# A change to a kernel

A Trainium2 kernel in raw Bass. Each change is traced through the code before it is run; then its result is given, and at the end why.

## The inputs

From the reference program:

~~~python
kernel_name = 'mk_decoder_preln_d2_seqx_r8_d2a8e2'
~~~

The reference program's inputs, by name, type and shape:

~~~text
x: float32 [16, 128, 128]
ctx_512: float32 [16, 120, 64]
L0_attn_W_in: float32 [128, 512]
L0_attn_W_delta: float32 [256, 256]
L0_attn_b_delta: float32 [256]
L0_attn_W_B: float32 [256, 16]
L0_attn_W_C: float32 [256, 16]
L0_attn_A_log: float32 [256, 16]
L0_attn_D_param: float32 [256]
L0_attn_W_out: float32 [256, 128]
L0_xattn_Wq: float32 [128, 128]
L0_xattn_bq: float32 [128]
L0_xattn_Wk: float32 [64, 128]
L0_xattn_bk: float32 [128]
L0_xattn_Wv: float32 [64, 128]
L0_xattn_bv: float32 [128]
L0_ffn_w_router: float32 [128, 8]
L0_ffn_w1: float32 [8, 128, 256]
L0_ffn_w3: float32 [8, 128, 256]
L0_ffn_w2: float32 [8, 256, 128]
L0_ffn_sw1: float32 [128, 256]
L0_ffn_sw3: float32 [128, 256]
L0_ffn_sw2: float32 [256, 128]
L1_attn_omega: float32 [1, 1, 256]
L1_attn_Win: float32 [512, 128]
L1_attn_Wl: float32 [256, 256]
L1_attn_bl: float32 [256]
L1_attn_Wv: float32 [256, 256]
L1_attn_bv: float32 [256]
L1_attn_Wout: float32 [128, 256]
L1_xattn_Wq: float32 [128, 128]
L1_xattn_bq: float32 [128]
L1_xattn_Wk: float32 [64, 128]
L1_xattn_bk: float32 [128]
L1_xattn_Wv: float32 [64, 128]
L1_xattn_bv: float32 [128]
L1_xattn_Wo: float32 [128, 128]
L1_xattn_bo: float32 [128]
L1_ffn_gate_wi: float32 [128, 512]
L1_ffn_gate_bi: float32 [512]
L1_ffn_gate_wo: float32 [512, 128]
L1_ffn_gate_bo: float32 [128]
L1_ffn_exp_wi: float32 [8, 128, 512]
L1_ffn_exp_bi: float32 [8, 512]
L1_ffn_exp_wo: float32 [8, 512, 128]
L1_ffn_exp_bo: float32 [8, 128]
~~~

## The kernel

This version passes the check below. Parts that the changes do not touch are left out, as marked.

~~~python
import numpy as np
import concourse.bass as bass
from concourse import mybir
from contextlib import ExitStack
F32 = mybir.dt.float32
BF16 = mybir.dt.bfloat16
F32R = mybir.dt.float32r
ALU = mybir.AluOpType
ACT = mybir.ActivationFunctionType
AX = mybir.AxisListType
P = 128
B, T, D = 16, 128, 128
N = B * T
GB = 4
NG = B // GB
GT = GB * T
DI = 256
HI = DI // P
NS = 16
LK, DC = 120, 64
E = 8
H0 = 256
# ... lines 23 to 25 left out
NH, DK = 16, 8
HQ = 4
EPS = 1e-5
SELU_L = 1.0507009873554805
SELU_A = 1.6732632423543772
SELU_LA = SELU_L * SELU_A
NLN = 6
EB = 8
UR = 8
def decoder_program(nc, a, out):
    with ExitStack() as ctx:
        def sb(name, shape, dt=F32):
            return ctx.enter_context(nc.sbuf_tensor(name, shape, dt))
        def sem(name):
            return ctx.enter_context(nc.semaphore(name))
        ps = ctx.enter_context(nc.psum_tensor("ps", [P, 8, GT], F32))
        X = sb("X", [P, B, D])
        LN = sb("LN", [P, 2, N])
        xn = LN[:, 0, :].rearrange("p (b d) -> p b d", b=B)
        xnT = LN[:, 1, :]
        stats = sb("stats", [P, B, 6])
        mv = sb("mv", [P, B, 2])
        rstd = sb("rstd", [P, B])
        mhalf = sb("mhalf", [P, B])
        ident = sb("ident", [P, P])
        ones = sb("ones", [P, P])
        sel = sb("sel", [3 * 32, 32, P], BF16)
        bc3 = sb("bc3", [3 * 32, N], BF16)
        hmask = sb("hmask", [P, HQ])
        tri = sb("tri", [P, E, E])
# ... lines 56 to 84 left out
        with nc.sbuf_tensor("R", [P, 4, 2, 2 * GT], F32) as R:
            pass
        sb("over_R0", [P, 2, 2 * GT])
        xhl = sb("xhl", [P, 2, N], F32R)
        whl = sb("whl", [P, 2, 2, GT], F32R)
        with nc.sbuf_tensor("G", [P, 6, HI, N], F32) as G:
# ... lines 91 to 93 left out
        kz = sb("kz", [P, 2, 2, HQ * LK], F32R)
        ew1 = R[:, 0, :, :].rearrange("p s (w n) -> p s w n", w=2)
        S = {}
        for name in (
            "x_in0", "x_in1", "x_in2", "x_in3", "w_mamba", "w_ctx", "w_lru", "w_att", "w_gate", "w_e0a", "w_e0b", "w_e1a", "w_e1b", "out_sent",
            "const", "const_rest", "dve_step", "act_step", "pool_step",
            "ln_stats", "ln_xn", "ln_tr", "ln_xnT", "ln_lo", "w_upper", "w_split",
            "in_mm", "in_silu", "dl_mm", "dl_abs", "dl_exp", "dl_relu", "dl_ln", "dl_done", "bc_mm", "bc_split",
            "diag_ready", "b_bcast", "c_bcast", "decay_0", "decay", "b_copied", "drive", "scanned", "hc", "y_acc", "y_gated", "a_out", "a_res",
            "q_mm", "q_ev", "k_mm", "k_ev", "v_mm", "v_ev", "sc_mm", "sc_max", "sc_exp", "pt_mm", "pt_ev", "pv_mm", "pv_res",
            "rt_mm", "rt_sub", "rt_exp", "rt_cw", "up_mm", "silu0", "hid0", "down0", "res0",
            "xz_mm", "xz_ev", "l_mm", "l_ev", "v2_mm", "v2_ev", "lam_done", "z_silu", "sq_done", "vv_mm", "vv_read", "nb_done",
            "w_done", "dots_in", "vl_done", "r_dot", "r_s", "r_r", "r_acc", "r_g", "r_h", "r_lm", "g1_ready", "d_out", "d_res",
# ... lines 107 to 113 left out
            def __init__(self, eng, s):
                self.eng, self.s, self.n = eng, s, 0
            def __call__(self, ins):
                self.n += 1
                ins.then_inc(self.s, 1)
                self.eng.wait_ge(self.s, self.n)
        block = ctx.enter_context(nc.Block())
        SPLIT = (0, 2, 3, 5)
        PARTS = ((0, 0), (0, 1), (1, 0))
        ln_bank = lambda i, g: g + 4 * (i == 5)
        wslot = lambda n: (n + 1) % 2
        N_E0, N_WIN1, N_GATE, N_E1 = 1, E + 2, E + 3, E + 4
        gcols = lambda g: slice(g * GT, (g + 1) * GT)
        gb = lambda g: slice(g * GB, (g + 1) * GB)
        GBUF = lambda i: G[:, i, :, :]
# ... lines 129 to 162 left out
        def bank(i, n=1):
            return ps[:, i:i + n, :]
        @block.sync
        def _(sp):
            for g in range(NG):
                sp.dma_start(X[:, gb(g), :], a["x"].rearrange("b t d -> t b d")[:, gb(g), :]).then_inc(S[f"x_in{g}"], 16)
            half = lambda ap: ap.rearrange("(k p) n -> p k n", p=P)
            row = lambda ap: ap.rearrange("(o n) -> o n", o=1)
            tiles = lambda ap: ap.rearrange("p (m n) -> p m n", n=P)
            def load(s, pairs):
                for name, src in pairs:
                    sp.dma_start(w[name][:], src).then_inc(S[s], 16)
            load("w_mamba", (("W_in", tiles(a["W_in"])), ("W_delta", half(a["W_delta"])), ("b_delta", a["b_delta"]),
                             ("W_BC", half(a["W_BC"])), ("A_log", half(a["A_log"])), ("D_param", a["D_param"]),
                             ("W_out", half(a["W_out"])), ("omega", a["omega"])))
            load("w_ctx", (("ctxT", a["ctxT"]), ("Wq0", a["Wq0"]), ("bq0", a["bq0"]), ("Wk0", a["Wk0"]),
                           ("Wv0", a["Wv0"]), ("router0", a["router0"])))
            load("w_lru", (("Win1", tiles(a["Win1"])), ("Wl", half(a["Wl"])), ("bl", a["bl"]),
                           ("Wv", half(a["Wv"])), ("bv", a["bv"]), ("Wout1", half(a["Wout1"]))))
            load("w_att", (("Wq1", a["Wq1"]), ("bq1", a["bq1"]), ("Wk1", a["Wk1"]), ("Wv1", a["Wv1"]),
                           ("Wo1", a["Wo1"]), ("bo1", row(a["bo1"]))))
            load("w_gate", (("gate_wi", tiles(a["gate_wi"])), ("gate_bi", a["gate_bi"]),
                            ("gate_wo", half(a["gate_wo"])), ("gate_bo", row(a["gate_bo"])),
                            ("exp_bi", a["exp_bi"]), ("exp_bo", a["exp_bo"])))
            def expert0(slot, s, w1, w3, w2):
                sp.dma_start(ew0[:, slot, 0, :], w1).then_inc(S[s], 16)
                sp.dma_start(ew0[:, slot, 1, :], w3).then_inc(S[s], 16)
                sp.dma_start(ew0[:, slot, 2, :].rearrange("p (m n) -> p m n", m=M0), half(w2)).then_inc(S[s], 16)
            expert0(0, "w_e0a", a["w1"][0], a["w3"][0], a["w2"][0])
            expert0(1, "w_e0b", a["w1"][1], a["w3"][1], a["w2"][1])
            for e in range(2, E + 1):
                sp.wait_ge(S["down0"], NG * (e - 1))
                if e < E:
                    expert0(e % 2, "w_e0b" if e % 2 else "w_e0a", a["w1"][e], a["w3"][e], a["w2"][e])
                else:
                    expert0(0, "w_e0a", a["sw1"], a["sw3"], a["sw2"])
            def expert1(slot, s, e):
                sp.dma_start(ew1[:, slot, 0, :], a["exp_wi"][e]).then_inc(S[s], 16)
                sp.dma_start(ew1[:, slot, 1, :].rearrange("p (m n) -> p m n", m=M1), half(a["exp_wo"][e])).then_inc(S[s], 16)
            sp.wait_ge(S["y_gated"], NG)
            for e in range(E):
                if e >= 2:
                    sp.wait_ge(S["down1"], NG * (e - 1))
                expert1(e % 2, "w_e1b" if e % 2 else "w_e1a", e)
            for g in range(NG):
                sp.wait_ge(S["res1"], NG * (E - 1) + g + 1)
                sp.dma_start(out.rearrange("b t d -> t b d")[:, gb(g), :], X[:, gb(g), :]).then_inc(S["out_sent"], 16)
            sp.wait_ge(S["out_sent"], 16 * NG)
        @block.gpsimd
        def _(pool):
            step = Chain(pool, S["pool_step"])
            gp = nc.gpsimd
            def normalize(i, groups=range(NG)):
                for g in groups:
                    pool.wait_ge(S["ln_stats"], i * NG + g + 1)
                    if i >= 1:
                        pool.wait_ge(S["ln_tr"], (i - 1) * NG + g + 1)
                    step(gp.tensor_tensor(rstd[:, gb(g)], small[:, 0, gb(g)], mhalf[:, gb(g)], ALU.pow))
                    for b in range(g * GB, (g + 1) * GB):
                        ins = gp.tensor_scalar(xn[:, b, :], X[:, b, :], mv[:, b, 0:1], rstd[:, b:b + 1], ALU.subtract, ALU.mult)
                    ins.then_inc(S["ln_xn"], 1)
            def split(n, src):
                step(gp.tensor_copy(whl[:, wslot(n), 0], src))
                gp.tensor_tensor(whl[:, wslot(n), 1], src, whl[:, wslot(n), 0].bitcast(F32), ALU.subtract).then_inc(S["w_split"], 1)
            step(gp.memset(mhalf[:], -0.5))
            step(gp.memset(ident[:], 0.0))
            gp.affine_select(out=ident[:], in_=ident[:], compare_op=ALU.not_equal, fill=1.0, base=0,
                             pattern=[[-1, P]], channel_multiplier=1).then_inc(S["const"], 1)
            normalize(0)
            gp.memset(ones[:], 1.0)
            step(gp.memset(sel[:], 0.0))
            for k in range(3):
                part = sel[32 * k:32 * k + 32, :, :]
                step(gp.affine_select(out=part, in_=part, compare_op=ALU.not_equal, fill=1.0, base=0,
                                      pattern=[[-1, 32], [0, P]], channel_multiplier=1))
# ... lines 238 to 242 left out
            for r in range(P // 32):
# ... lines 244 to 246 left out
                step(gp.affine_select(out=part, in_=part, compare_op=ALU.is_ge, fill=0.0, base=DK - 1,
                                      pattern=[[DK, HQ]], channel_multiplier=-1))
            gp.memset(cw1[:], 0.0).then_inc(S["const_rest"], 1)
            for g in range(NG):
                pool.wait_ge(S["dl_done"], 2 * g + 2)
                for n in range(NS):
                    i, j = g * NS + n, n % 2
                    pool.wait_ge(S["b_copied"], i + 1)
                    if i >= 2:
                        pool.wait_ge(S["scanned"], i - 1)
                    gp.tensor_tensor(
                        dBu[:, j, :].rearrange("p (h n) -> p h n", h=HI), duT[:, :, gcols(g)],
                        Bsb[:, j:j + 1, :].broadcast_to([P, HI, GT]), ALU.mult).then_inc(S["drive"], 1)
            step(gp.memset(nones[:], -1.0))
            normalize(1)
            def split_e0(e):
                pool.wait_ge(S["w_e0b" if e % 2 else "w_e0a"], 48 * (e // 2 + 1))
                if e >= 2:
                    pool.wait_ge(S["up_mm"], M0 * NG * (e - 1))
                split(N_E0 + e, ew0[:, e % 2, 0:2].rearrange("p w n -> p (w n)"))
            split_e0(0)
            split_e0(1)
            normalize(2)
            for e in range(2, E + 1):
                split_e0(e)
            pool.wait_ge(S["w_lru"], 16 * 6)
            pool.wait_ge(S["up_mm"], M0 * NG * E)
            split(N_WIN1, w["Win1"][:].rearrange("p m n -> p (m n)"))
            normalize(3)
            tok = lambda buf, g: buf[:, :, gcols(g)].rearrange("p h (b t) -> p h b t", b=GB)
            for g in range(NG):
                for buf, src, ready in ((vb, nb, "vv_read"), (vw, ww, "w_done")):
                    pool.wait_ge(S[ready], g + 1)
                    if buf is vb:
                        pool.wait_ge(S["nb_done"], g + 1)
                    gp.memset(tok(buf, g)[:, :, :, 0:1], 0.0)
                    gp.tensor_tensor(tok(buf, g)[:, :, :, 1:T], tok(vv, g)[:, :, :, 1:T], tok(src, g)[:, :, :, 0:T - 1],
                                     ALU.mult).then_inc(S["dots_in"], 1)
            at = lambda buf, t: buf.rearrange("p h (b t) -> p h b t", b=B)[:, :, :, bass.ds(t, 1)].rearrange("p h b o -> p h (b o)")
            def add_drive(t, k):
                pool.wait_ge(S["r_lm"], t)
                gp.tensor_tensor(grec[:, k % 2], lm[:, (k - 1) % 2, 0], at(nb, t), ALU.subtract).then_inc(S["r_g"], 1)
            with pool.Fori(0, T - 2 * UR + 1, UR) as t0:
                for k in range(1, UR + 1):
                    add_drive(t0 + k, k)
            for t in range(T - UR + 1, T):
                add_drive(t, t % UR)
            pool.wait_ge(S["hk_ev"], NG)
            step(gp.tensor_copy(khl[:, 0].bitcast(F32R), k1T))
            gp.tensor_tensor(khl[:, 1].bitcast(F32R), k1T, khl[:, 0], ALU.subtract).then_inc(S["hk_split"], 1)
            pool.wait_ge(S["d_out"], NG)
            step(gp.memset(vz, 0.0))
            normalize(4)
            def keys(b):
                if b >= 2:
                    pool.wait_ge(S["hs_mm"], 2 * (b - 1))
                for i in range(2):
                    ins = gp.tensor_tensor(kz[:, b % 2, i, :].rearrange("p (j k) -> p j k", j=HQ),
                                           khl[:, i, b, :].unsqueeze(1).broadcast_to([P, HQ, LK]),
                                           hmask[:].unsqueeze(2).broadcast_to([P, HQ, LK]), ALU.mult)
                ins.then_inc(S["kz_ready"], 1)
            pool.wait_ge(S["hk_split"], 1)
            keys(0)
            pool.wait_ge(S["bo_ev"], 1)
            pool.wait_ge(S["ln_xn"], 5 * NG)
            gp.tensor_tensor(X[:], X[:], bo_b.unsqueeze(1).broadcast_to([P, B, D]), ALU.add).then_inc(S["bo_add"], 1)
            for b in range(B):
                if b + 1 < B:
                    keys(b + 1)
                if b >= 2:
                    pool.wait_ge(S["ho_mm"], b - 1)
                for j in range(HQ):
                    ins = gp.tensor_copy(vz[0:LK, b % 2, j].rearrange("p (r i d) -> p r i d", r=4, i=HQ)[:, :, j, :],
                                         v1S[0:LK, b, :].rearrange("p (r i d) -> p r i d", r=4, i=HQ)[:, :, j, :])
                ins.then_inc(S["vz_ready"], 1)
                for q in range(2):
                    hh = slice(8 * q, 8 * q + 8)
                    pool.wait_ge(S["hs_inv"], 2 * b + q + 1)
                    if b:
                        pool.wait_ge(S["ht_mm"], 2 * b - 1 + q)
                    if q == 0 and b % GB == GB - 2 and b > GB:
                        normalize(5, (b // GB - 1,))
                    gp.tensor_tensor(n1[:, hh, :], e1[:, hh, :], small[:, 3, hh].unsqueeze(2).broadcast_to([P, 8, LK]), ALU.mult)\
                        .then_inc(S["hs_norm"], 1)
            pool.wait_ge(S["w_gate"], 16 * 6)
            split(N_GATE, w["gate_wi"][:].rearrange("p m n -> p (m n)"))
            def split_e1(e):
                pool.wait_ge(S["w_e1b" if e % 2 else "w_e1a"], 32 * (e // 2 + 1))
                if e >= 2:
                    pool.wait_ge(S["up1_mm"], M1 * NG * (e - 1))
                elif e == 1:
                    pool.wait_ge(S["gu_mm"], M1 * NG)
                split(N_E1 + e, ew1[:, e % 2, 0])
            normalize(5, (NG - 1,))
            for e in range(E):
                split_e1(e)
        @block.scalar
        def _(act):
            sc = nc.scalar
            step = Chain(act, S["act_step"])
            def xnT_copy(i, groups=range(NG)):
                for g in groups:
                    act.wait_ge(S["ln_tr"], i * NG + g + 1)
                    src = bank(ln_bank(i, g))[:, 0, :]
                    if i == 2:
                        sc.copy(xnT[:, gcols(g)], src)
                    sc.copy((xhl[:, 0] if i in SPLIT else xnT)[:, gcols(g)], src).then_inc(S["ln_xnT"], 1)
            act.wait_ge(S["w_mamba"], 16 * 8)
            sc.copy(whl[:, wslot(0), 0], w["W_in"][:].rearrange("p m n -> p (m n)")).then_inc(S["w_upper"], 1)
            step(sc.activation(negA[:].rearrange("p h n -> p (h n)"), w["A_log"][:].rearrange("p h n -> p (h n)"), ACT.Exp))
            step(sc.mul(negA[:].rearrange("p h n -> p (h n)"), negA[:].rearrange("p h n -> p (h n)"), -1.0))
            step(sc.activation(coef[:, 1, :], w["omega"][:], ACT.Abs))
            step(sc.activation(coef[:, 1, :], coef[:, 1, :], ACT.Exp, scale=-1.0))
            sc.activation(coef[:, 1, :], coef[:, 1, :], ACT.Ln, bias=1.0).then_inc(S["omega_ln"], 1)
            xnT_copy(0, (0,))
            for g in range(NG):
                if g + 1 < NG:
                    xnT_copy(0, (g + 1,))
                for m in range(4):
                    act.wait_ge(S["in_mm"], 4 * g + m + 1)
                    dst = uT if m < HI else zT
                    sc.activation(dst[:, m % HI, gcols(g)], bank(4 + m)[:, 0, :], ACT.Silu).then_inc(S["in_silu"], 1)
            for g in range(NG):
                for m in range(HI):
                    act.wait_ge(S["dl_mm"], HI * g + m + 1)
                    sc.activation(tmpT[:, m, gcols(g)], bank(2 * (g % 2) + m)[:, 0, :], ACT.Abs,
                                  bias=w["b_delta"][:, m:m + 1]).then_inc(S["dl_abs"], 1)
                act.wait_ge(S["dl_abs"], HI * (g + 1))
                sc.activation(tmpT[:, :, gcols(g)], tmpT[:, :, gcols(g)], ACT.Exp, scale=-1.0).then_inc(S["dl_exp"], 1)
            for g in range(NG):
                act.wait_ge(S["dl_exp"], g + 1)
                sc.activation(tmpT[:, :, gcols(g)], tmpT[:, :, gcols(g)], ACT.Ln, bias=1.0).then_inc(S["dl_ln"], 1)
            def b_copy(i):
                act.wait_ge(S["b_bcast"], i + 1)
                if i >= 2:
                    act.wait_ge(S["drive"], i - 1)
                sc.copy(Bsb[:, i % 2, :], bank(4)[:, 0, :]).then_inc(S["b_copied"], 1)
            b_copy(0)
            for g in range(NG):
                act.wait_ge(S["dl_done"], 2 * g + 1)
                for n in range(NS):
# ... lines 388 to 392 left out
                    for m in range(HI):
                        sc.activation(
                            bank(2 * j + m)[:, 0, :].rearrange("p (b t) -> p b t", b=GB)[:, :, 1:T],
                            dT[:, m, gcols(g)].rearrange("p (b t) -> p b t", b=GB)[:, :, 1:T], ACT.Exp,
                            scale=negA[:, m, n:n + 1]).then_inc(S["decay"], 1)
            act.wait_ge(S["y_gated"], NG)
            for g in range(NG):
                act.wait_ge(S["k_mm"], g + 1)
                sc.copy(kT[:, gb(g), :], bank(4 + g)[:, 0, 0:GB * LK].rearrange("p (b k) -> p b k", b=GB)).then_inc(S["k_ev"], 1)
            for g in range(NG):
                act.wait_ge(S["v_mm"], g + 1)
                sc.copy(vS[0:LK, gb(g), :], bank(4 + g)[0:LK, 0, :].rearrange("p (b d) -> p b d", b=GB)).then_inc(S["v_ev"], 1)
            xnT_copy(1)
            for g in range(NG):
                act.wait_ge(S["q_mm"], g + 1)
                sc.activation(qT[:, gcols(g)], bank(4 + g)[:, 0, :], ACT.Identity, bias=w["bq0"][:, 0:1]).then_inc(S["q_ev"], 1)
            for g in range(NG):
                act.wait_ge(S["sc_max"], g + 1)
                for b in range(GB):
                    sc.activation(pr[:, g * GB + b, :], bank(g)[:, 0, b * LK:(b + 1) * LK], ACT.Exp,
                                  bias=small[:, 1, g * GB + b:g * GB + b + 1],
                                  accum_out=small[:, 2, g * GB + b:g * GB + b + 1]).then_inc(S["sc_exp"], 1)
            xnT_copy(2)
            for i in range((E + 1) * NG):
                for m in range(M0):
                    k = M0 * i + m
                    act.wait_ge(S["up_mm"], k + 1)
                    if i >= 2:
                        act.wait_ge(S["hid0"], k + 1 - 2 * M0)
                    sc.activation(sh[:, i % 2, m * GT:(m + 1) * GT], bank(m)[:, 0, :], ACT.Silu).then_inc(S["silu0"], 1)
                if i == 0:
                    act.wait_ge(S["rt_sub"], 1)
                    sc.activation(router[:, 1, :, :], router[:, 0, :, :], ACT.Exp).then_inc(S["rt_exp"], 1)
            xnT_copy(3)
            act.wait_ge(S["coef_done"], 1)
            def xz_copy(g):
                for m in range(4):
                    act.wait_ge(S["xz_mm"], 4 * g + m + 1)
                    sc.copy((xi if m < HI else z1)[:, m % HI, gcols(g)], bank(4 + m)[:, 0, :]).then_inc(S["xz_ev"], 1)
            xz_copy(0)
            for g in range(NG):
# ... lines 434 to 445 left out
            for g in range(NG):
                act.wait_ge(S["hk_mm"], g + 1)
                sc.copy(k1T[:, gb(g), :], bank(4 + g)[:, 0, 0:GB * LK].rearrange("p (b k) -> p b k", b=GB)).then_inc(S["hk_ev"], 1)
            for g in range(NG):
                act.wait_ge(S["hv_mm"], g + 1)
                act.wait_ge(S["g1_ready"], NG)
                sc.copy(v1S[0:LK, gb(g), :], bank(4 + g)[0:LK, 0, :].rearrange("p (b d) -> p b d", b=GB)).then_inc(S["hv_ev"], 1)
            act.wait_ge(S["bo_mm"], 1)
            sc.copy(bo_b, bank(4)[:, 0, 0:P]).then_inc(S["bo_ev"], 1)
            xnT_copy(4)
            for g in range(NG):
                act.wait_ge(S["hq_mm"], g + 1)
                sc.activation(qhl[:, 0, gcols(g)], bank(4 + g)[:, 0, :], ACT.Identity, bias=w["bq1"][:, 0:1]).then_inc(S["hq_ev"], 1)
            def head_out_copy(b):
                act.wait_ge(S["ho_mm"], b + 1)
                if b:
                    act.wait_ge(S["hw_mm"], b)
                for r in range(4):
                    rows = slice(32 * r, 32 * r + 32)
                    ins = sc.copy(oT[rows, :], bank(6)[rows, 0, r * T:(r + 1) * T])
                ins.then_inc(S["ho_ev"], 1)
            for b in range(-1, B):
                if b >= 1:
                    head_out_copy(b - 1)
                for q in range(2):
# ... lines 471 to 476 left out
                    if b + 1 < B:
                        c = b + 1
                        act.wait_ge(S["hs_sub"], 2 * c + q + 1)
                        if c:
                            act.wait_ge(S["hs_norm"], 2 * c - 1 + q)
                        sc.activation(e1[:, 8 * q:8 * q + 8, :], p1[:, 8 * q:8 * q + 8, :], ACT.Exp,
                                      scale=float(DK) ** -0.5).then_inc(S["hs_exp"], 1)
            head_out_copy(B - 1)
            xnT_copy(5)
            def selu(i, slot, banks, lin_bias, exp_bias, mm_s, act_s):
                for m in range(M1):
                    act.wait_ge(S[mm_s], M1 * i + m + 1)
                    sc.activation(G[:, 0, slot, m * GT:(m + 1) * GT], banks[:, m, :], ACT.Exp, bias=exp_bias[m])
                    sc.activation(G[:, 1, slot, m * GT:(m + 1) * GT], banks[:, m, :], ACT.Relu, bias=lin_bias[m],
                                  scale=SELU_L).then_inc(S[act_s], 1)
            act.wait_ge(S["coef_sp"], 1)
            for g in range(NG):
# ... lines 494 to 505 left out
        def _(dve):
            v = nc.vector
            step = Chain(dve, S["dve_step"])
            def ln_stats(i, g):
                bs = range(g * GB, (g + 1) * GB)
                for b in bs:
                    ins = v.bn_stats(stats[:, b, :], X[:, b, :])
                step(ins)
                for b in bs:
                    ins = v.bn_aggr(mv[:, b, :], stats[:, b, :])
                step(ins)
                v.tensor_scalar(small[:, 0, gb(g)], mv[:, gb(g), 1], EPS, None, ALU.add).then_inc(S["ln_stats"], 1)
            def ln_lower(i, g):
                dve.wait_ge(S["ln_xnT"], i * NG + g + 1)
                v.tensor_tensor(xhl[:, 1, gcols(g)], bank(ln_bank(i, g))[:, 0, :], xhl[:, 0, gcols(g)].bitcast(F32),
                                ALU.subtract).then_inc(S["ln_lo"], 1)
            def layer_norm(i, complete):
                for g in range(NG + 2):
                    if g < NG:
                        complete(g)
                        ln_stats(i, g)
                    if g >= 2 and i in SPLIT:
                        ln_lower(i, g - 2)
# ... lines 529 to 542 left out
            def x_ready(g):
                dve.wait_ge(S[f"x_in{g}"], 16)
                if g == NG - 1:
                    dve.wait_ge(S["w_upper"], 1)
                    v.tensor_tensor(whl[:, wslot(0), 1], w["W_in"][:].rearrange("p m n -> p (m n)"),
                                    whl[:, wslot(0), 0].bitcast(F32), ALU.subtract).then_inc(S["w_split"], 1)
            layer_norm(0, x_ready)
            dve.wait_ge(S["w_mamba"], 16 * 8)
            dve.wait_ge(S["const"], 1)
            for m in range(HI):
                v.tensor_scalar(diagD[:, m, :], ident[:], w["D_param"][:, m:m + 1], None, ALU.mult).then_inc(S["diag_ready"], 1)
            step(v.tensor_scalar(coef[:, 0, :], w["omega"][:], 0.0, None, ALU.max))
            dve.wait_ge(S["omega_ln"], 1)
            step(v.tensor_tensor(coef[:, 3, :], coef[:, 0, :], coef[:, 1, :], ALU.add))
            v.tensor_scalar(coef[:, 2, :], coef[:, 3, :], -8.0, None, ALU.mult).then_inc(S["coef_done"], 1)
            def bc_split(g):
                dve.wait_ge(S["bc_mm"], g + 1)
                psBC = bank(4 + g)[0:2 * NS, 0, :]
                rem = yT[0:2 * NS, 0, gcols(g)]
                mid = yT[0:2 * NS, 1, gcols(g)].bitcast(BF16)[:, 0:GT]
                step(v.tensor_copy(bc3[0:32, gcols(g)], psBC))
                step(v.tensor_tensor(rem, psBC, bc3[0:32, gcols(g)], ALU.subtract))
                step(v.tensor_copy(mid, rem))
                v.tensor_copy(bc3[32:64, gcols(g)], mid)
                v.tensor_tensor(bc3[64:96, gcols(g)], rem, mid, ALU.subtract).then_inc(S["bc_split"], 1)
            def relu_delta(g):
                for m in range(HI):
                    dve.wait_ge(S["dl_abs"], HI * g + m + 1)
                    v.tensor_scalar(dT[:, m, gcols(g)], bank(2 * (g % 2) + m)[:, 0, :], w["b_delta"][:, m:m + 1], 0.0,
                                    ALU.add, ALU.max).then_inc(S["dl_relu"], 1)
            def delta_and_drive(g):
                dve.wait_ge(S["dl_ln"], g + 1)
                dve.wait_ge(S["dl_relu"], HI * (g + 1))
                v.tensor_tensor(dT[:, :, gcols(g)], dT[:, :, gcols(g)], tmpT[:, :, gcols(g)], ALU.add).then_inc(S["dl_done"], 1)
                dve.wait_ge(S["dl_done"], 2 * g + 1)
                v.tensor_tensor(duT[:, :, gcols(g)], dT[:, :, gcols(g)], uT[:, :, gcols(g)], ALU.mult).then_inc(S["dl_done"], 1)
# ... lines 579 to 607 left out
            def add_out(done, res):
                def complete(g):
                    dve.wait_ge(S[done], g + 1)
                    v.tensor_tensor(X[:, gb(g), :], X[:, gb(g), :], bank(g)[:, 0, :].rearrange("p (b d) -> p b d", b=GB),
                                    ALU.add).then_inc(S[res], 1)
                    dve.wait_ge(S[res], g + 1)
                return complete
# ... lines 615 to 622 left out
            def add_attended(g):
                dve.wait_ge(S["sc_exp"], GB * (g + 1))
                step(v.reciprocal(small[:, 3, gb(g)], small[:, 2, gb(g)]))
                dve.wait_ge(S["pv_mm"], g + 1)
                for b in range(GB):
                    bi = g * GB + b
                    v.scalar_tensor_tensor(X[:, bi, :], bank(g)[:, 0, b * D:(b + 1) * D], small[:, 3, bi:bi + 1], X[:, bi, :],
                                           ALU.mult, ALU.add).then_inc(S["pv_res"], 1)
                dve.wait_ge(S["pv_res"], GB * (g + 1))
            layer_norm(2, add_attended)
            def choose_experts():
                dve.wait_ge(S["rt_mm"], 1)
                lg = bank(7)[:, 0, 0:B * E].rearrange("p (b e) -> p b e", b=B)
                step(v.tensor_reduce(small[:, 1, :], lg, AX.X, ALU.max))
                v.tensor_tensor(router[:, 0], lg, small[:, 1, :].unsqueeze(2).broadcast_to([P, B, E]), ALU.subtract)\
                    .then_inc(S["rt_sub"], 1)
                dve.wait_ge(S["rt_exp"], 1)
                choose(router[:, 1], cw0[:, :, 0:E]).then_inc(S["rt_cw"], 1)
                dve.wait_ge(S["rt_cw"], 1)
            def add_expert(i, cw, e, dn, rs):
                g = i % NG
                dve.wait_ge(S[dn], i + 1)
                for b in range(GB):
                    bi = g * GB + b
                    ins = v.scalar_tensor_tensor(X[:, bi, :], bank(4 + i % 2)[:, 0, b * D:(b + 1) * D], cw[:, bi, e:e + 1],
                                                 X[:, bi, :], ALU.mult, ALU.add)
                ins.then_inc(S[rs], 1)
# ... lines 650 to 670 left out
            def v_and_square(g):
                for m in range(HI):
                    dve.wait_ge(S["v2_mm"], HI * g + m + 1)
                    v.tensor_scalar(vv[:, m, gcols(g)], bank(2 - 2 * m)[:, 0, :], w["bv"][:, m:m + 1], None, ALU.add)\
                        .then_inc(S["v2_ev"], 1)
                dve.wait_ge(S["v2_ev"], HI * (g + 1))
                v.tensor_tensor(sq[:, :, gcols(g)], vv[:, :, gcols(g)], vv[:, :, gcols(g)], ALU.mult).then_inc(S["sq_done"], 1)
# ... lines 678 to 698 left out
            def to_next(t, k):
                src = lamvl.rearrange("p i h (b t) -> p i h b t", b=B)[:, :, :, :, bass.ds(t + 1, 1)]
                h = at(xi, t).unsqueeze(1).broadcast_to([P, 2, HI, B])
                return v.tensor_tensor(lm[:, k % 2], src.rearrange("p i h b o -> p i h (b o)"), h, ALU.mult)
# ... lines 703 to 735 left out
            def head_sums(b, q):
                hh = slice(8 * q, 8 * q + 8)
                dve.wait_ge(S["hs_exp"], 2 * b + q + 1)
                step(v.tensor_reduce(small[:, 2, hh], e1[:, hh, :], AX.X, ALU.add))
                if b:
                    dve.wait_ge(S["hs_norm"], 2 * b - 1 + q)
                v.reciprocal(small[:, 3, hh], small[:, 2, hh]).then_inc(S["hs_inv"], 1)
# ... lines 743 to 774 left out
            def selu_sum(i, slot, a_s, h_s):
                dve.wait_ge(S[a_s], M1 * (i + 1))
                step(v.tensor_scalar(G[:, 0, slot, :], G[:, 0, slot, :], 1.0, 1.0, ALU.min, ALU.subtract))
                v.scalar_tensor_tensor(G[:, 2, slot, :], G[:, 0, slot, :], SELU_LA, G[:, 1, slot, :], ALU.mult,
                                       ALU.add).then_inc(S[h_s], 1)
# ... lines 780 to 825 left out
        def _(pe):
            mm = nc.tensor.matmul
            def transpose_xn(i, g):
                pe.wait_ge(S["ln_xn"], i * NG + g + 1)
                for b in range(GB):
                    ins = nc.tensor.transpose(bank(ln_bank(i, g))[:, 0, b * T:(b + 1) * T], xn[:, g * GB + b, :], ident[:])
                ins.then_inc(S["ln_tr"], 1)
            def down(i, ks, lhs, rhs, o, width=D):
                for b in range(GB):
                    for k in range(ks):
                        ins = mm(bank(o)[:, 0, b * width:(b + 1) * width], lhs(k, b), rhs(k), start=k == 0, stop=k == ks - 1)
                return ins
            def up(out, n, m, g):
                for k, (i, j) in enumerate(PARTS):
                    ins = mm(out, whl[:, wslot(n), i, m * P:(m + 1) * P], xhl[:, j, gcols(g)], start=k == 0, stop=k == 2)
                return ins
# ... lines 842 to 871 left out
            def broadcast(bank_i, r, g, s):
                mm(bank(bank_i)[:, 0, :], sel[:, r, :], bc3[:, gcols(g)],
                   start=True, stop=True).then_inc(S[s], 1)
            def b_ahead(n, g, i):
                pe.wait_ge(S["b_copied"], i + 2)
                broadcast(4, n, g, "b_bcast")
            def c_row(n, g, i):
                pe.wait_ge(S["hc"], i)
                broadcast(5, n + NS, g, "c_bcast")
            def y_sum(i, j, last=False):
                pe.wait_ge(S["hc"], i + 1)
                for m in range(HI):
                    ins = mm(bank(6 + m)[:, 0, :], ident[:], hC[:, j, m * GT:(m + 1) * GT], start=False, stop=last,
                             skip_group_check=True)
                ins.then_inc(S["y_acc"], 1)
# ... lines 887 to 974 left out
            pe.wait_ge(S["w_lru"], 16 * 6)
            pe.wait_ge(S["w_split"], N_WIN1 + 1)
            def xz(g):
                pe.wait_ge(S["ln_lo"], 2 * NG + g + 1)
                if g == 0:
                    pe.wait_ge(S["res0"], (E + 1) * NG)
                for m in range(4):
                    if g:
                        pe.wait_ge(S["xz_ev"], 4 * g - 3 + m)
                    up(bank(4 + m)[:, 0, :], N_WIN1, m, g).then_inc(S["xz_mm"], 1)
            def lam_or_v(g, wt, banks, done, freed):
                for m in range(HI):
                    if freed[m][1] > 0:
                        pe.wait_ge(S[freed[m][0]], freed[m][1])
                    for k in range(HI):
                        ins = mm(bank(banks[m])[:, 0, :], wt[:, k, m * P:(m + 1) * P], xi[:, k, gcols(g)],
                                 start=k == 0, stop=k == HI - 1)
                    ins.then_inc(S[done], 1)
            def v_dot_v(g):
                pe.wait_ge(S["sq_done"], g + 1)
                if g:
                    pe.wait_ge(S["vv_read"], g)
                for k in range(HI):
                    ins = mm(bank(3)[:, 0, :], ones[:], sq[:, k, gcols(g)], start=k == 0, stop=k == HI - 1)
                ins.then_inc(S["vv_mm"], 1)
            xz(0)
            for g in range(NG):
# ... lines 1002 to 1004 left out
                if g == 0:
                    pe.wait_ge(S["ln_lo"], 3 * NG)
                lam_or_v(g, w["Wl"], (0, 1), "l_mm", (("v2_ev", HI * g), ("l_ev", HI * g)))
                lam_or_v(g, w["Wv"], (2, 0), "v2_mm", (("v2_ev", HI * g - 1), ("l_ev", HI * g + 1)))
# ... lines 1009 to 1016 left out
            def dot(t, k):
                pe.wait_ge(S["r_lm"], t - 1)
                for h in range(HI):
                    ins = mm(ps[:, k % 4, bass.ds(col(t, k), B)], ones[:], lm[:, k % 2, 1, h, :], start=False, stop=h == HI - 1,
                             skip_group_check=True)
                ins.then_inc(S["r_dot"], 1)
# ... lines 1023 to 1030 left out
                    .then_inc(S["d_out"], 1)
            pe.wait_ge(S["w_att"], 16 * 6)
            for g in range(NG):
                mm(bank(4 + g)[:, 0, 0:GB * LK], w["Wk1"][:], w["ctxT"][:, gb(g), :].rearrange("p b k -> p (b k)"),
                   start=True, stop=True).then_inc(S["hk_mm"], 1)
            for g in range(NG):
                transpose_xn(4, g)
                pe.wait_ge(S["hk_ev"], g + 1)
                for b in range(GB):
                    ins = mm(bank(4 + g)[0:LK, 0, b * D:(b + 1) * D], w["ctxT"][:, g * GB + b, :], w["Wv1"][:], start=True, stop=True)
                ins.then_inc(S["hv_mm"], 1)
            pe.wait_ge(S["hv_ev"], 1)
            mm(bank(4)[:, 0, 0:P], ones[0:1, :], w["bo1"][:], start=True, stop=True).then_inc(S["bo_mm"], 1)
            pe.wait_ge(S["hv_ev"], NG)
            pe.wait_ge(S["bo_ev"], 1)
            for g in range(NG):
                pe.wait_ge(S["ln_xnT"], 4 * NG + g + 1)
                mm(bank(4 + g)[:, 0, :], w["Wq1"][:], xnT[:, gcols(g)], start=True, stop=True).then_inc(S["hq_mm"], 1)
            def head_scores(b, q):
                pe.wait_ge(S["kz_ready"], b + 1)
                for r in range(2 * q, 2 * q + 2):
                    rows = slice(32 * r, 32 * r + 32)
                    for n, (i, j) in enumerate(((0, 0), (0, 1), (1, 0))):
                        ins = mm(bank(r)[:, 0, 0:HQ * LK], qhl[rows, i, b * T:(b + 1) * T], kz[rows, b % 2, j, :],
                                 start=n == 0, stop=n == 2)
                ins.then_inc(S["hs_mm"], 1)
            def head_values(b):
                pe.wait_ge(S["ht_ev"], 2 * b + 2)
                pe.wait_ge(S["vz_ready"], b + 1)
                if b:
                    pe.wait_ge(S["ho_ev"], b)
                for j in range(HQ):
                    ins = mm(bank(6)[:, 0, :].rearrange("p (r q) -> p r q", r=4), vz[0:LK, b % 2, j, :],
                             n1T[0:LK].rearrange("p (r j) q -> p j r q", j=HQ)[:, j], start=j == 0, stop=j == HQ - 1)
                ins.then_inc(S["ho_mm"], 1)
            def head_out(b):
                pe.wait_ge(S["ho_ev"], b + 1)
                if b:
                    pe.wait_ge(S["hw_res"], b)
                mm(bank(7)[:, 0, 0:P], oT, w["Wo1"][:], start=True, stop=True).then_inc(S["hw_mm"], 1)
            pe.wait_ge(S["hq_lo"], NG)
            head_scores(0, 0)
# ... lines 1073 to 1091 left out
            def logits(g):
                pe.wait_ge(S["g_hid"], g + 1)
                for b in range(GB):
                    o = bank(4 + g)[:, 0, b * D:(b + 1) * D]
                    for m in range(M1):
                        mm(o, G[:, 2, g % 2, m * GT + b * T:m * GT + (b + 1) * T], w["gate_wo"][:, m, :], start=m == 0, stop=False)
                    ins = mm(o, ones[0:1, :], w["gate_bo"][:], start=False, stop=True)
                ins.then_inc(S["gl_mm"], 1)
            pe.wait_ge(S["w_split"], N_GATE + 1)
            for g in range(NG):
                pe.wait_ge(S["ln_lo"], 3 * NG + g + 1)
                if g == 0:
                    pe.wait_ge(S["hs_sub"], 2 * B)
# ... lines 1105 to 1147 left out
def kernel(**inputs):
# ... lines 1149 to 1152 left out
    I = {k: _np.asarray(v) for k, v in inputs.items()}
# ... lines 1154 to 1169 left out
    for name, src in (("Win1", "Win"), ("Wl", "Wl"), ("Wv", "Wv"), ("Wout1", "Wout")):
# ... lines 1171 to 1178 left out
    for name, v in lay.items():
        v = _np.ascontiguousarray(v)
        arrays[f"in_{name}_dram"] = v
        args[name] = nc.dram_tensor(f"in_{name}_dram", v.shape, _mybir.dt.from_np(v.dtype), kind="ExternalInput").ap()
    res = nc.dram_tensor("out_0_dram", (B, T, D), F32, kind="ExternalOutput").ap()
# ... lines 1184 to 1187 left out
~~~

## The check

Each version is built for the chip and then run in the instruction-level simulator with its race detector on. The run must end, and the outputs must be finite and agree with the reference within bounds. A version can fail by a data race, a semaphore race, a deadlock, NaN or inf, wrong values, a read of memory that it has not written, or a refusal by the build. The simulator fills memory that was never written with NaN and refuses most reads of bytes that still belong to an earlier tile.

## Change 1, to the kernel above

~~~diff
--- before.py
+++ after.py
@@ -46,6 +46,7 @@
         stats = sb("stats", [P, B, 6])
         mv = sb("mv", [P, B, 2])
         rstd = sb("rstd", [P, B])
+        nmean, shift = stats[:, :, 0], stats[:, :, 1]
         mhalf = sb("mhalf", [P, B])
         ident = sb("ident", [P, P])
         ones = sb("ones", [P, P])
@@ -97,7 +98,7 @@
         for name in (
             "x_in0", "x_in1", "x_in2", "x_in3", "w_mamba", "w_ctx", "w_lru", "w_att", "w_gate", "w_e0a", "w_e0b", "w_e1a", "w_e1b", "out_sent",
             "const", "const_rest", "dve_step", "act_step", "pool_step",
-            "ln_stats", "ln_xn", "ln_tr", "ln_xnT", "ln_lo", "w_upper", "w_split",
+            "ln_stats", "ln_scale", "ln_xn", "ln_tr", "ln_xnT", "ln_lo", "w_upper", "w_split",
             "in_mm", "in_silu", "dl_mm", "dl_abs", "dl_exp", "dl_relu", "dl_ln", "dl_done", "bc_mm", "bc_split",
             "diag_ready", "b_bcast", "c_bcast", "decay_0", "decay", "b_copied", "drive", "scanned", "hc", "y_acc", "y_gated", "a_out", "a_res",
             "q_mm", "q_ev", "k_mm", "k_ev", "v_mm", "v_ev", "sc_mm", "sc_max", "sc_exp", "pt_mm", "pt_ev", "pv_mm", "pv_res",
@@ -212,15 +213,11 @@
         def _(pool):
             step = Chain(pool, S["pool_step"])
             gp = nc.gpsimd
-            def normalize(i, groups=range(NG)):
+            def ln_scale(i, groups=range(NG)):
                 for g in groups:
                     pool.wait_ge(S["ln_stats"], i * NG + g + 1)
-                    if i >= 1:
-                        pool.wait_ge(S["ln_tr"], (i - 1) * NG + g + 1)
                     step(gp.tensor_tensor(rstd[:, gb(g)], small[:, 0, gb(g)], mhalf[:, gb(g)], ALU.pow))
-                    for b in range(g * GB, (g + 1) * GB):
-                        ins = gp.tensor_scalar(xn[:, b, :], X[:, b, :], mv[:, b, 0:1], rstd[:, b:b + 1], ALU.subtract, ALU.mult)
-                    ins.then_inc(S["ln_xn"], 1)
+                    gp.tensor_tensor(shift[:, gb(g)], nmean[:, gb(g)], rstd[:, gb(g)], ALU.mult).then_inc(S["ln_scale"], 1)
             def split(n, src):
                 step(gp.tensor_copy(whl[:, wslot(n), 0], src))
                 gp.tensor_tensor(whl[:, wslot(n), 1], src, whl[:, wslot(n), 0].bitcast(F32), ALU.subtract).then_inc(S["w_split"], 1)
@@ -228,7 +225,7 @@
             step(gp.memset(ident[:], 0.0))
             gp.affine_select(out=ident[:], in_=ident[:], compare_op=ALU.not_equal, fill=1.0, base=0,
                              pattern=[[-1, P]], channel_multiplier=1).then_inc(S["const"], 1)
-            normalize(0)
+            ln_scale(0)
             gp.memset(ones[:], 1.0)
             step(gp.memset(sel[:], 0.0))
             for k in range(3):
@@ -258,7 +255,7 @@
                         dBu[:, j, :].rearrange("p (h n) -> p h n", h=HI), duT[:, :, gcols(g)],
                         Bsb[:, j:j + 1, :].broadcast_to([P, HI, GT]), ALU.mult).then_inc(S["drive"], 1)
             step(gp.memset(nones[:], -1.0))
-            normalize(1)
+            ln_scale(1)
             def split_e0(e):
                 pool.wait_ge(S["w_e0b" if e % 2 else "w_e0a"], 48 * (e // 2 + 1))
                 if e >= 2:
@@ -266,13 +263,13 @@
                 split(N_E0 + e, ew0[:, e % 2, 0:2].rearrange("p w n -> p (w n)"))
             split_e0(0)
             split_e0(1)
-            normalize(2)
+            ln_scale(2)
             for e in range(2, E + 1):
                 split_e0(e)
             pool.wait_ge(S["w_lru"], 16 * 6)
             pool.wait_ge(S["up_mm"], M0 * NG * E)
             split(N_WIN1, w["Win1"][:].rearrange("p m n -> p (m n)"))
-            normalize(3)
+            ln_scale(3)
             tok = lambda buf, g: buf[:, :, gcols(g)].rearrange("p h (b t) -> p h b t", b=GB)
             for g in range(NG):
                 for buf, src, ready in ((vb, nb, "vv_read"), (vw, ww, "w_done")):
@@ -296,7 +293,7 @@
             gp.tensor_tensor(khl[:, 1].bitcast(F32R), k1T, khl[:, 0], ALU.subtract).then_inc(S["hk_split"], 1)
             pool.wait_ge(S["d_out"], NG)
             step(gp.memset(vz, 0.0))
-            normalize(4)
+            ln_scale(4)
             def keys(b):
                 if b >= 2:
                     pool.wait_ge(S["hs_mm"], 2 * (b - 1))
@@ -325,7 +322,7 @@
                     if b:
                         pool.wait_ge(S["ht_mm"], 2 * b - 1 + q)
                     if q == 0 and b % GB == GB - 2 and b > GB:
-                        normalize(5, (b // GB - 1,))
+                        ln_scale(5, (b // GB - 1,))
                     gp.tensor_tensor(n1[:, hh, :], e1[:, hh, :], small[:, 3, hh].unsqueeze(2).broadcast_to([P, 8, LK]), ALU.mult)\
                         .then_inc(S["hs_norm"], 1)
             pool.wait_ge(S["w_gate"], 16 * 6)
@@ -337,20 +334,30 @@
                 elif e == 1:
                     pool.wait_ge(S["gu_mm"], M1 * NG)
                 split(N_E1 + e, ew1[:, e % 2, 0])
-            normalize(5, (NG - 1,))
+            ln_scale(5, (NG - 1,))
             for e in range(E):
                 split_e1(e)
         @block.scalar
         def _(act):
             sc = nc.scalar
             step = Chain(act, S["act_step"])
-            def xnT_copy(i, groups=range(NG)):
-                for g in groups:
-                    act.wait_ge(S["ln_tr"], i * NG + g + 1)
-                    src = bank(ln_bank(i, g))[:, 0, :]
-                    if i == 2:
-                        sc.copy(xnT[:, gcols(g)], src)
-                    sc.copy((xhl[:, 0] if i in SPLIT else xnT)[:, gcols(g)], src).then_inc(S["ln_xnT"], 1)
+            def normalize(i, g):
+                act.wait_ge(S["ln_scale"], i * NG + g + 1)
+                for b in range(g * GB, (g + 1) * GB):
+                    ins = sc.activation(xn[:, b, :], X[:, b, :], ACT.Identity, scale=rstd[:, b:b + 1], bias=shift[:, b:b + 1])
+                ins.then_inc(S["ln_xn"], 1)
+            def copy_xnT(i, g):
+                act.wait_ge(S["ln_tr"], i * NG + g + 1)
+                src = bank(ln_bank(i, g))[:, 0, :]
+                if i == 2:
+                    sc.copy(xnT[:, gcols(g)], src)
+                sc.copy((xhl[:, 0] if i in SPLIT else xnT)[:, gcols(g)], src).then_inc(S["ln_xnT"], 1)
+            def layer_norm(i):
+                for g in range(NG + 1):
+                    if g < NG:
+                        normalize(i, g)
+                    if g:
+                        copy_xnT(i, g - 1)
             act.wait_ge(S["w_mamba"], 16 * 8)
             sc.copy(whl[:, wslot(0), 0], w["W_in"][:].rearrange("p m n -> p (m n)")).then_inc(S["w_upper"], 1)
             step(sc.activation(negA[:].rearrange("p h n -> p (h n)"), w["A_log"][:].rearrange("p h n -> p (h n)"), ACT.Exp))
@@ -358,10 +365,13 @@
             step(sc.activation(coef[:, 1, :], w["omega"][:], ACT.Abs))
             step(sc.activation(coef[:, 1, :], coef[:, 1, :], ACT.Exp, scale=-1.0))
             sc.activation(coef[:, 1, :], coef[:, 1, :], ACT.Ln, bias=1.0).then_inc(S["omega_ln"], 1)
-            xnT_copy(0, (0,))
-            for g in range(NG):
-                if g + 1 < NG:
-                    xnT_copy(0, (g + 1,))
+            for g in range(NG):
+                normalize(0, g)
+                if 1 <= g < NG - 1:
+                    copy_xnT(0, g - 1)
+            for g in range(NG):
+                if g >= 1 and g + 1 < NG:
+                    copy_xnT(0, g + 1)
                 for m in range(4):
                     act.wait_ge(S["in_mm"], 4 * g + m + 1)
                     dst = uT if m < HI else zT
@@ -402,7 +412,7 @@
             for g in range(NG):
                 act.wait_ge(S["v_mm"], g + 1)
                 sc.copy(vS[0:LK, gb(g), :], bank(4 + g)[0:LK, 0, :].rearrange("p (b d) -> p b d", b=GB)).then_inc(S["v_ev"], 1)
-            xnT_copy(1)
+            layer_norm(1)
             for g in range(NG):
                 act.wait_ge(S["q_mm"], g + 1)
                 sc.activation(qT[:, gcols(g)], bank(4 + g)[:, 0, :], ACT.Identity, bias=w["bq0"][:, 0:1]).then_inc(S["q_ev"], 1)
@@ -412,7 +422,7 @@
                     sc.activation(pr[:, g * GB + b, :], bank(g)[:, 0, b * LK:(b + 1) * LK], ACT.Exp,
                                   bias=small[:, 1, g * GB + b:g * GB + b + 1],
                                   accum_out=small[:, 2, g * GB + b:g * GB + b + 1]).then_inc(S["sc_exp"], 1)
-            xnT_copy(2)
+            layer_norm(2)
             for i in range((E + 1) * NG):
                 for m in range(M0):
                     k = M0 * i + m
@@ -423,7 +433,7 @@
                 if i == 0:
                     act.wait_ge(S["rt_sub"], 1)
                     sc.activation(router[:, 1, :, :], router[:, 0, :, :], ACT.Exp).then_inc(S["rt_exp"], 1)
-            xnT_copy(3)
+            layer_norm(3)
             act.wait_ge(S["coef_done"], 1)
             def xz_copy(g):
                 for m in range(4):
@@ -452,7 +462,7 @@
                 sc.copy(v1S[0:LK, gb(g), :], bank(4 + g)[0:LK, 0, :].rearrange("p (b d) -> p b d", b=GB)).then_inc(S["hv_ev"], 1)
             act.wait_ge(S["bo_mm"], 1)
             sc.copy(bo_b, bank(4)[:, 0, 0:P]).then_inc(S["bo_ev"], 1)
-            xnT_copy(4)
+            layer_norm(4)
             for g in range(NG):
                 act.wait_ge(S["hq_mm"], g + 1)
                 sc.activation(qhl[:, 0, gcols(g)], bank(4 + g)[:, 0, :], ACT.Identity, bias=w["bq1"][:, 0:1]).then_inc(S["hq_ev"], 1)
@@ -481,8 +491,12 @@
                             act.wait_ge(S["hs_norm"], 2 * c - 1 + q)
                         sc.activation(e1[:, 8 * q:8 * q + 8, :], p1[:, 8 * q:8 * q + 8, :], ACT.Exp,
                                       scale=float(DK) ** -0.5).then_inc(S["hs_exp"], 1)
+                if b % GB == GB - 2 and b > GB:
+                    normalize(5, b // GB - 1)
             head_out_copy(B - 1)
-            xnT_copy(5)
+            normalize(5, NG - 1)
+            for g in range(NG):
+                copy_xnT(5, g)
             def selu(i, slot, banks, lin_bias, exp_bias, mm_s, act_s):
                 for m in range(M1):
                     act.wait_ge(S[mm_s], M1 * i + m + 1)
@@ -514,6 +528,7 @@
                 for b in bs:
                     ins = v.bn_aggr(mv[:, b, :], stats[:, b, :])
                 step(ins)
+                v.tensor_scalar(nmean[:, gb(g)], mv[:, gb(g), 0], -1.0, None, ALU.mult)
                 v.tensor_scalar(small[:, 0, gb(g)], mv[:, gb(g), 1], EPS, None, ALU.add).then_inc(S["ln_stats"], 1)
             def ln_lower(i, g):
                 dve.wait_ge(S["ln_xnT"], i * NG + g + 1)
@@ -1034,7 +1049,6 @@
                 mm(bank(4 + g)[:, 0, 0:GB * LK], w["Wk1"][:], w["ctxT"][:, gb(g), :].rearrange("p b k -> p (b k)"),
                    start=True, stop=True).then_inc(S["hk_mm"], 1)
             for g in range(NG):
-                transpose_xn(4, g)
                 pe.wait_ge(S["hk_ev"], g + 1)
                 for b in range(GB):
                     ins = mm(bank(4 + g)[0:LK, 0, b * D:(b + 1) * D], w["ctxT"][:, g * GB + b, :], w["Wv1"][:], start=True, stop=True)
@@ -1043,9 +1057,12 @@
             mm(bank(4)[:, 0, 0:P], ones[0:1, :], w["bo1"][:], start=True, stop=True).then_inc(S["bo_mm"], 1)
             pe.wait_ge(S["hv_ev"], NG)
             pe.wait_ge(S["bo_ev"], 1)
-            for g in range(NG):
-                pe.wait_ge(S["ln_xnT"], 4 * NG + g + 1)
-                mm(bank(4 + g)[:, 0, :], w["Wq1"][:], xnT[:, gcols(g)], start=True, stop=True).then_inc(S["hq_mm"], 1)
+            for g in range(NG + 1):
+                if g < NG:
+                    transpose_xn(4, g)
+                if g:
+                    pe.wait_ge(S["ln_xnT"], 4 * NG + g)
+                    mm(bank(3 + g)[:, 0, :], w["Wq1"][:], xnT[:, gcols(g - 1)], start=True, stop=True).then_inc(S["hq_mm"], 1)
             def head_scores(b, q):
                 pe.wait_ge(S["kz_ready"], b + 1)
                 for r in range(2 * q, 2 * q + 2):
~~~

### Trace

1. Hunks in order.
 - `nmean, shift` become views of columns 0 and 1 of `stats` (six floats per batch); no new space.
 - New semaphore `ln_scale`.
 - Pool `normalize` becomes `ln_scale`: it writes `rstd`, then `shift`. The `ln_tr` wait and the xn writes leave Pool; six call sites are renamed.
 - ACT gains `normalize`, `copy_xnT`, `layer_norm`. Layer 0 is unrolled by hand, layers 1 to 4 call `layer_norm`, layer 5 is spread over the head loop.
 - DVE `ln_stats` also writes `nmean`.
 - PE layer 4: `transpose_xn(4, g)` moves from the hv loop to a skewed loop with the q matmuls.

2. Operands. `shift[:, b:b + 1]` and `rstd[:, b:b + 1]` are [P,1] fp32 SBUF operands; ACTIVATE computes func(scale*in+bias) and takes per-partition pointers for both. Pool's `tensor_tensor` touches only SBUF. Strides of 24 bytes are plain free-dimension steps. The value is x*rstd + (-mean)*rstd, which equals the old (x-mean)*rstd up to fp32 rounding. The sign is right: `nmean` is mv column 0 times -1.0.

3. Does `nmean` destroy statistics that `bn_aggr` still needs? `step(ins)` after the four `bn_aggr` makes DVE wait for the last one, and the Trainium skill (PSUM page) calls the VectorE queue strict FIFO. The write to column 0 therefore follows all four reads. For the signal, `nmean` has no increment of its own; the next DVE op carries `ln_stats`. The Trainium skill's VectorE page says a next op that is held does not start until the pipe empties, though that is not a visibility fence for same-engine reads. Here the reader is Pool, behind the later op's completion, so the earlier write is done.

4. Pool: `step(... pow)` waits on `rstd` before the product reads it; `shift` then increments `ln_scale`. ACT waits `i * NG + g + 1`. For i=0,g=0 that is 1; for i=2,g=1 it is 10; for i=5,g=3 it is 24. Pool calls run layers 0..4 with four groups each, then (5,0),(5,1),(5,2),(5,3): 24 increments in that order, from one engine.

5. Can the next layer's `bn_stats` overwrite `shift`, or Pool overwrite `rstd`, while ACT still reads? For group g, where DVE goes through its `layer_norm`, `ln_stats(i+1, g)` follows `complete(g)`, as in `add_out`: `dve.wait_ge(S[done], g + 1)`. That output descends from the transposes behind `ln_xn`, which ACT raises on the last of its four activations. Reads of X by ACT are covered by the same signal against residual adds. Groups occupy different batches in `stats`, so a neighbour group's write is disjoint.

6. Removed wait: `pool.wait_ge(S["ln_tr"], (i - 1) * NG + g + 1)` kept xn from being overwritten before its transpose was done. Now ACT writes xn, and ACT itself executed `copy_xnT(i-1, g)`, which waits `ln_tr` for exactly that count. Layer 0's copies: loop one gives g=0 and 1 (at trips 1 and 2), loop two gives 2 (trip 1) and 3 (trip 2). All four occur before layer 1, and all of layer 4's before layer 5.

7. Layer 0 progress. ACT order: N0, N1, C0, N2, C1, N3, silu g0, C2, silu g1, C3, silu g2, silu g3. The order of copies and silus is the former one. N3 needs DVE's fourth `ln_stats`; before it DVE runs `ln_lower(0,0)`, needing C0, already past. `x_ready(3)` needs `w_upper`, issued at the start of ACT. `ln_lower(0,1)` comes after stats 3 and needs C1, which precedes N3. No cycle in the printed lines.

8. Layer 2: N0, N1, C0, N2, C1, N3, C2, C3 against DVE stats 2, lower 0, stats 3, lower 1: the same fit. Could a transposition of layer 3 stand on PE before the last expert's up matmuls, so that ACT's silu loop and PE wait on each other? Its bank is g, and the up results that ACT's silu reads use `bank(m)`. The old ACT copied layer 3 only after every silu, so a transpose to bank 0 placed earlier would have been overwritten there. Group 0 at least must follow the ups, and the later groups follow it.

9. Layer 1: ACT does the four k copies, the four v copies, then `layer_norm(1)`. If PE transposed layer 1 between k and v, as old layer 4 did, `ln_xn` would now come from an ACT still waiting on `v_mm`. The PE lines for layer 1 lie in 887 to 974, left out and untouched. Nothing printed shows such interleaving, so this stays a risk, not a finding.

10. Layer 4. Old PE had exactly that interleaving; the change removes it. New PE: hk, hv (waits `hk_ev`), bo, then `hv_ev` NG and `bo_ev`, then T0, T1, q0, T2, q1, T3, q2, q3. ACT: hk copies, hv copies, bo copy, then N0, N1, C0 and so on. N0 needs Pool: `hk_ev`, `d_out`, memset of vz, `ln_scale(4)`; none waits on later ACT work. Banks: T_g uses g; q uses `bank(3 + g)` for g=1..4, that is 4..7, with `gcols(g - 1)` and `ln_xnT` 17..20. This matches the old pairs. Banks 4..7 were drained by `hv_ev` and `bo_ev`; banks 0..3 were read by DVE before the `ln_stats` that leads to T_g.

11. Pool's add of `bo_b` to all of X waits `ln_xn` 5*NG = 20. That count formerly came from Pool; now it is ACT's fourth group of layer 4, so the write follows every read. ACT reaches it without `bo_add`, since PE's q path does not need it. The pair closes.

12. The moved transposes also took an `ln_xn` wait out of the hv path. The `v1S` copy still waits `hv_mm` and `g1_ready` NG, and PE runs matmuls in order behind `d_out`. Where `v1S` and `bo_b` are placed is left out.

13. Layer 5 in the head loop: at b=6, 10, 14 ACT normalizes groups 0, 1, 2 after the exps of c=b+1. Those exps wait `hs_norm` 2b+1 and 2b+2; Pool runs `ln_scale(5, ·)` at b, q=0, before raising 2b+1. The scale is issued earlier, so ACT adds no new circular wait. Group 3 comes after `head_out_copy(15)`; Pool's last `ln_scale` follows the gate split, which waits only for the load. Transposes go to banks 4..7, and bank 6 and 7 serve heads. ACT's copies come at the end, as before.

14. Weighing: counts, banks and buffer reuse agree. The riskiest new access is ACT's write of xn without Pool's `ln_tr` wait, closed by `act.wait_ge(S["ln_tr"], i * NG + g + 1)` in the previous layer's `copy_xnT`. The main remaining doubt is a deadlock at layer 1 through unseen PE lines. The forecast is a pass.

Verdict before the run: it passes the check (chance of passing: 77 in 100).

### Result

The version passed the check.

## Why change 1 passed

A near version deadlocked:

~~~text
DeadlockException: Deadlock detected!
simulate(): machine quiescent with 52 timeline(s) still parked — deadlock:
  core 0 I-128: parked on SemWait { wait: SyncWait { sync_type: semaphore, id: 234, ant_name: Some("down1"), wait_mode: sem_ge_imm, wait_value: Some(4), wait_reg: None }, receive_overhead_ns: 0 }
  core 0 I-1854: parked on SemWait { wait: SyncWait { sync_type: semaphore, id: 203, ant_name: Some("hv_mm"), wait_mode: sem_ge_imm, wait_value: Some(1), wait_reg: None }, receive_overhead_ns: 4 }
[cut]
~~~

From that version to this one:

~~~diff
--- before.py
+++ after.py
@@ -1050,5 +1050,4 @@
                    start=True, stop=True).then_inc(S["hk_mm"], 1)
             for g in range(NG):
-                transpose_xn(4, g)
                 pe.wait_ge(S["hk_ev"], g + 1)
                 for b in range(GB):
@@ -1059,7 +1058,10 @@
             pe.wait_ge(S["hv_ev"], NG)
             pe.wait_ge(S["bo_ev"], 1)
-            for g in range(NG):
-                pe.wait_ge(S["ln_xnT"], 4 * NG + g + 1)
-                mm(bank(4 + g)[:, 0, :], w["Wq1"][:], xnT[:, gcols(g)], start=True, stop=True).then_inc(S["hq_mm"], 1)
+            for g in range(NG + 1):
+                if g < NG:
+                    transpose_xn(4, g)
+                if g:
+                    pe.wait_ge(S["ln_xnT"], 4 * NG + g)
+                    mm(bank(3 + g)[:, 0, :], w["Wq1"][:], xnT[:, gcols(g - 1)], start=True, stop=True).then_inc(S["hq_mm"], 1)
             def head_scores(b, q):
                 pe.wait_ge(S["kz_ready"], b + 1)
~~~

PE could most easily have broken this change in layer 4. ACT now raises `ln_xn`, and it reaches `layer_norm(4)` only after the four `v1S` copies, each behind `act.wait_ge(S["hv_mm"], g + 1)`.

The near version kept `transpose_xn(4, g)` at the head of PE's hv loop. For g=0 that call waits for `ln_xn` at 17 (4*NG + 0 + 1), and the hv matmuls that raise `hv_mm` come later in the same PE stream. ACT waits for PE and PE for ACT.

The message fits: I-1854 is parked on `hv_mm` at 1, likely ACT's first hv copy. I-128, on `down1` at 4, is likely sync's expert load at e=2, stalled downstream. PE's own wait is not in the printed part.

This version issues all hv and bo matmuls first. Then `for g in range(NG + 1)` runs T0, T1, q0, T2, q1, T3, q2, q3, which matches ACT's N0, N1, C0, N2, C1, N3, C2, C3. In the kernel before the change Pool raised `ln_xn` without needing `hv_mm`, so the early transpose was harmless there.

The deciding rule comes from the code: an engine's waits hold back everything after them in its stream, so the two streams must admit a common order.

On a chip. No chip run of this version is shown, and a pass in the simulator leaves that open.

The trace in hindsight. The forecast was right. Step 10 decided it: it named the old interleaving, noted its removal and ran both new orders.

Step 1 is false at "six call sites are renamed": the diff renames seven, namely layers 0, 1, 2, 3, 4 and two for layer 5.

Steps 8 and 9 rested on left-out PE lines; step 8 inferred a placement from what the old kernel would have overwritten. Steps 5, 10 and 13 also lean on unprinted DVE and PE parts. The pass settles the doubt about layer 1 for the simulator: no cycle arose there. It also settles step 12's doubt over `v1S` and `bo_b` for that run.

To carry over. When work that raises a semaphore moves to another engine, list what that engine waits for before reaching it, and check that no consumer waits for that semaphore ahead of the instructions that satisfy those waits.
